# A change to a kernel

A Trainium2 kernel in raw Bass. Each change is traced through the code before it is run; then its result is given, and at the end why.

## The inputs

From the reference program:

~~~python
kernel_name = 'mk_flamingo_gated_d2_seqx_r8_72f58e'
~~~

The reference program's inputs, by name, type and shape:

~~~text
x: float32 [8, 128, 512]
ctx_4096: float32 [8, 128, 512]
mask_SxS2_bk0: bool [128, 128]
g_xattn: float32 [2]
g_ffn: float32 [2]
L0_ffn_lora_A: float32 [8, 16, 512]
L0_ffn_lora_B: float32 [8, 512, 16]
L0_ffn_W: float32 [512, 512]
L0_ffn_bias: float32 [512]
L0_ffn_lora_weights: float32 [8]
L1_xattn_w_q: float32 [512, 512]
L1_xattn_w_k: float32 [128, 512]
L1_xattn_w_v: float32 [128, 512]
L1_xattn_w_out: float32 [512, 512]
L1_ffn_A: float32 [64, 16, 512]
L1_ffn_B: float32 [64, 512, 16]
L1_ffn_Wr: float32 [64, 512]
~~~

## The kernel

This version passes the check below. Parts that the changes do not touch are left out, as marked.

~~~python
from contextlib import ExitStack
import numpy as np
import concourse.bass as bass
from concourse import mybir
F32 = mybir.dt.float32
BF16 = mybir.dt.bfloat16
F32R = mybir.dt.float32r
ALU = mybir.AluOpType
ACT = mybir.ActivationFunctionType
AX = mybir.AxisListType.X
B, S, D = 8, 128, 512
P = 128
C = D // P
PAIRS = B // 2
EPS = 1e-5
DELAYS = 9
TAKEN = -2.0 ** 127
# ... lines 18 to 20 left out
HEADS, GROUPS, DH = 32, 8, 16
HPG = HEADS // GROUPS
PAIRS_G = GROUPS // 2
VW = DH + 1
SLOTS = (0, 1, 0), (0, 0, 1)
TOP_ROW = 3 * 32
STACK = TOP_ROW + 4
EXPERTS, TOPK, RANK = 64, 16, 16
# ... lines 29 to 56 left out
MATS = list(transform_matrices())
def flamingo_kernel(nc, x, ctx_in, mask, mask_t, gates, w_base, lora_a, lora_b, lora_w, bias, wq, wk, wv, wo,
                    moe_a, moe_b, w_router, mats, parity, out):
    with ExitStack() as st:
        def sb(name, shape, dt=F32):
            return st.enter_context(nc.sbuf_tensor(name, shape, dt))
        def sem(name):
            return st.enter_context(nc.semaphore(name))
        def sems(name):
            return [sem(f"{name}{u}") for u in (0, 1)]
        X = sb("X", [P, B, D])
        stats = sb("stats", [P, B, 2])
        rstd = sb("rstd", [P, B])
        ident = sb("ident", [P, P])[:]
        ident_bf = sb("ident_bf", [P, P], BF16)
        mask_u8 = sb("mask_u8", [P, 2, S], mybir.dt.uint8)
        never = sb("never", [P, 2, S], BF16)
        par = sb("par", [P, 4])
        g_in = sb("g_in", [P, 4])
        tg = sb("tg", [P, 4])
        WQ = sb("WQ", [P, 2, C, D], F32R)
        WK = sb("WK", [P, 2, C, P], F32R)
        WV = sb("WV", [P, 2, C, P], F32R)
        WO = sb("WO", [P, 2, C, D], F32R)
        raw = sb("raw", [P, 4 * D])
        zero_eps = sb("zero_eps", [P, 2])
        neg_half = sb("neg_half", [P, 1])
        ctx_s = sb("ctx_s", [P, 2, D])
        xn = sb("xn", [P, 2, D])
# ... lines 86 to 90 left out
        def sb1(name, shape, dt=F32):
            return early.enter_context(nc.sbuf_tensor(name, shape, dt))
        M = sb1("M", [P, len(MATS), S])
        mat = {n: M[:, k, :] for k, n in enumerate(MATS)}
        W0 = sb1("W0", [P, C, D])
        W0p = sb1("W0p", [P, 2, C, D], F32R)
        xT2 = sb1("xT2", [P, 2, 2, C, P], F32R)
        xn2 = sb1("xn2", [P, 2, D])
        LA = sb1("LA", [P, D])
# ... lines 100 to 105 stand in the diff
        spec = [[products[:, u, k, :] for k in range(4)] for u in (0, 1)]
        x_plus_bias = [spectra[:, u, 0, :] for u in (0, 1)]
        less = sb1("less", [P, 2, 2, C, S + FILL])
        expc = sb1("expc", [P, 2, C, S])
        kept = sb1("kept", [P, 2, C, S])
        wts = sb1("wts", [P, 2, C, S])
        wT = sb1("wT", [P, 2, D])
        top9 = sb1("top9", [P, 2, C, DELAYS])
        nxt = sb1("nxt", [P, 2, C, 8])
        ninth = sb1("ninth", [P, 2, C, 8])
        ntop = sb1("ntop", [P, 2, C])
        vals = sb1("vals", [P, 2, C, DELAYS])
        vsum = sb1("vsum", [P, 2, 2, C])
        early.close()
        MA = sb("MA", [P, 2, C, KR], F32R)
        MB = sb("MB", [P, 2, KC, D], F32R)
        WR = sb("WR", [P, 2, C, EXPERTS], F32R)
        cT = sb("cT", [P, C, 2, 2, P], F32R)
        qp = sb("qp", [P, 2, 2, HPG, S], F32R)
        kp = sb("kp", [P, 2, 2, 2, S], F32R)
        kf = sb("kf", [P, 2, 2, S])
        qst = sb("qst", [P, 2, PAIRS_G, D], F32R)
# ... lines 128 to 131 left out
        ET = sb("ET", [P, 4, HPG, S])
# ... lines 133 to 138 left out
        re, rk, G = (ctx_s[:, :, k * EXPERTS:(k + 1) * EXPERTS] for k in (2, 3, 4))
        rt = ctx_s[:, :, 5 * EXPERTS:5 * EXPERTS + 16].rearrange("p u (k e) -> p u k e", k=2)
        rs = ctx_s[:, :, 5 * EXPERTS + 16:5 * EXPERTS + 20]
        q_turn = nc.dram_tensor("q_turn", (P, 2, 2, HPG * S), F32, kind="Internal").ap()
# ... lines 143 to 150 stand in the diff
        bn_done = [sem(f"bn_done{p}") for p in range(4)]
        mv_done = [sem(f"mv_done{p}") for p in range(4)]
        stats_done = [sem(f"stats_done{p}") for p in range(4)]
        rstd_done = [sem(f"rstd_done{p}") for p in range(4)]
        normed = [sem(f"normed{p}") for p in range(4)]
        x_new = [sems(f"x_new{p}_") for p in range(4)]
        a_mm, cyc_mm, cT_mm = sem("a_mm"), sem("cyc_mm"), sems("cT_mm")
        half_mm, cyc_twice, half_twice = sems("half_mm"), sems("cyc_twice"), sems("half_twice")
        cyc_out, half_out = sem("cyc_out"), sem("half_out")
        corr_prod, corr_mm = sem("corr_prod"), sem("corr_mm")
        top8, neg_top, less8, next8, ninth_set = (sem(n) for n in ("top8", "neg_top", "less8", "next8", "ninth_set"))
        less9, kept_mask, vals_sub, vals_exp = (sem(n) for n in ("less9", "kept_mask", "vals_sub", "vals_exp"))
        exp_c, vals_sum, inv_sum, w_built = (sem(n) for n in ("exp_c", "vals_sum", "inv_sum", "w_built"))
        wt_mm, wt_out, we_mm, wo_mm, spec_prod, inv_mm = (sem(n) for n in ("wt_mm", "wt_out", "we_mm", "wo_mm", "spec_prod", "inv_mm"))
        lora_mm, lora_folded, w0_high, w0_low = (sem(n) for n in ("lora_mm", "lora_folded", "w0_high", "w0_low"))
        x_bias = sem("x_bias")
        xT_mm = [sem(f"xT_mm{p}") for p in range(4)]
        xT_high = [sem(f"xT_high{p}") for p in range(4)]
        xT_low = [sem(f"xT_low{p}") for p in range(4)]
        y_mm = sem("y_mm")
        cT_high, cT_low, q_mm, q_high, q_low, k_mm, v_mm, k_set, k_high, k_low, v_set = (
            sem(n) for n in ("cT_high", "cT_low", "q_mm", "q_high", "q_low", "k_mm", "v_mm", "k_set", "k_high", "k_low", "v_set"))
        ones_set = sem("ones_set")
        stacked, maxima_in = sems("stacked"), sems("maxima_in")
        q_away, k_away = sem("q_away"), sem("k_away")
        score_mm, row_max, mT_mm, mT_high, mT_low = (sem(n) for n in ("score_mm", "row_max", "mT_mm", "mT_high", "mT_low"))
        less_mm, probs, av_mm = (sem(n) for n in ("less_mm", "probs", "av_mm"))
        inv_den, att_set, aT_mm, aT_high, aT_low, o_mm = (
            sem(n) for n in ("inv_den", "att_set", "aT_mm", "aT_high", "aT_low", "o_mm"))
        r_mm, h_mm, r_top, r_less, r_top2, r_less2, r_neg, r_exp, r_kept, r_sum, r_inv, gate_set = (
            sem(n) for n in ("r_mm", "h_mm", "r_top", "r_less", "r_top2", "r_less2", "r_neg", "r_exp",
# ... lines 182 to 193 stand in the diff
        MAX_BANKS = 8
        MAX_FIRST = 4
        MAX_STEPS = 0, 1
        MAX_TURN = 3
# ... lines 198 to 214 stand in the diff
                sp.dma_start(B2s[u][1:HALF], B2s[u][HALF + 1:S]).then_inc(cyc_twice[u], 16)
                sp.dma_start(B2s[u][0:1], ctx_in[b, S - 1:S]).then_inc(cyc_twice[u], 16)
                sp.wait_ge(half_out, 2 * b + 2)
                sp.dma_start(C1s[u][HALF:S], C1s[u][0:HALF]).then_inc(half_twice[u], 16)
                sp.dma_start(C2s[u][0:HALF], C2s[u][HALF:S]).then_inc(half_twice[u], 16)
            with sp.Fori(0, PAIRS - 1) as i:
                for u in (0, 1):
                    both_halves(2 * i + u, u)
                    sp.dma_start(ctx_s[:, u, :], ctx_in[2 * i + u + 2]).then_inc(ctx_ld[u], 16)
            for u in (0, 1):
                both_halves(B - 2 + u, u)
# ... lines 226 to 235 stand in the diff
                        after_group(u)
                    for slot, part in enumerate(SLOTS[0]):
                        sp.dma_start(qst[32 * slot:32 * slot + 32, u, :, :].bitcast(F32),
                                     q_turn.rearrange("(r p) w u n -> w u p r n", p=32)[part, u]).then_inc(stacked[u], 16)
                    if u == 0:
                        sp.wait_ge(k_away, 16 * pair + 16)
                    for slot, part in enumerate(SLOTS[1]):
                        sp.dma_start(kst[32 * slot:32 * slot + 32, u, :, :, :].rearrange("p r e n -> p r (e n)").bitcast(F32),
                                     k_turn.rearrange("(r p) w u n -> w u p r n", p=32)[part, u]).then_inc(stacked[u], 16)
            def maxima(i, u):
                sp.wait_ge(mT_low, 2 * i + u + 1)
                for e in (0, 1):
                    for part in (0, 1):
                        row = TOP_ROW + 2 * e + part
                        sp.dma_start(qst[row:row + 1, u, :, :].rearrange("p r (j n) -> p (r j) n", j=HPG).bitcast(F32),
# ... lines 251 to 253 left out
            with sp.Fori(0, PAIRS - 1) as i:
                for u in (0, 1):
                    sp.wait_ge(cT_mm[u], i + 1)
                    sp.dma_start(ctx_s[:, u, :], ctx_in[2 * i + u + 2]).then_inc(ctx_ld[u], 16)
                maxima(i, 1)
                stack(i + 1, lambda u: sp.wait_ge(less_mm, STEPS * i + GROUPS * (u + 1)))
                maxima(i + 1, 0)
            maxima(PAIRS - 1, 1)
            with sp.Fori(0, PAIRS) as i:
                for u in (0, 1):
                    sp.wait_ge(x_new[3][u], i + 2)
                    sp.dma_start(out[2 * i + u], X[:, 2 * i + u, :]).then_inc(stored, 16)
            sp.wait_ge(stored, 16 * B)
        @block.gpsimd
        def _(pool):
# ... lines 269 to 271 left out
            g.memset(neg_half[:], -0.5).then_inc(consts_set, 1)
            g.memset(less[:], STAND_IN).then_inc(consts_set, 1)
            g.memset(ninth[:], STAND_IN).then_inc(consts_set, 1)
            pool.wait_ge(consts_set, 5)
            def inverse_std(p, b, u):
# ... lines 277 to 290 stand in the diff
                if gate is not None:
                    g.tensor_scalar(w, w, tg[:, gate:gate + 1], factor, ALU.mult, ALU.mult).then_inc(raw_scaled, 1)
                    pool.wait_ge(raw_scaled, scales + 1)
                g.tensor_copy(parts[:, 0], w).then_inc(raw_high, 1)
                pool.wait_ge(raw_high, n + 1)
                g.tensor_tensor(parts[:, 1], w, parts[:, 0].bitcast(F32), ALU.subtract).then_inc(raw_split, 1)
            pool.wait_ge(tanh_done, 1)
            pool.wait_ge(lora_in, 16 * 5)
            g.tensor_scalar(lw[:, 1:2], lw[:, 0:1], tg[:, 1:2], 2.0, ALU.mult, ALU.mult).then_inc(scaled, 1)
            pool.wait_ge(scaled, 1)
# ... lines 301 to 314 stand in the diff
            with pool.Fori(0, PAIRS) as i:
                for u in (0, 1):
                    pool.wait_ge(x_new[1][u], i + 1)
                    pool.wait_ge(consts_set, 5)
                    g.tensor_tensor(x_plus_bias[u], X[:, 2 * i + u, :], BI[:], ALU.add).then_inc(x_bias, 1)
                for u in (0, 1):
# ... lines 321 to 327 stand in the diff
                    inverse_std(3, 2 * i + u, u)
        @block.scalar
# ... lines 330 to 336 stand in the diff
            act.dma_start(W0[:], w_base).then_inc(lora_in, 16)
            act.dma_start(LA[:], lora_a).then_inc(lora_in, 16)
            act.dma_start(LB[:], lora_b).then_inc(lora_in, 16)
            act.dma_start(lw[:, 0:1], lora_w).then_inc(lora_in, 16)
            act.dma_start(BI[:], bias).then_inc(lora_in, 16)
            act.wait_ge(gate_in, 16)
            a.activation(tg[:], g_in[:], ACT.Tanh).then_inc(tanh_done, 1)
            def copy(dst, src):
                return a.activation(dst, src, ACT.Copy)
            def spectra_out(b, u, i):
                k = 4 * u
                act.wait_ge(cyc_mm, b + 1)
                copy(B1s[u][0:HALF + 1], bank[0:HALF + 1, k + 3, :]).then_inc(cyc_out, 1)
                copy(B2s[u][HALF:S], bank[HALF:S, k + 3, :]).then_inc(cyc_out, 1)
# ... lines 351 to 356 stand in the diff
                act.wait_ge(less8, C * b + C)
                for c in range(C):
                    a.activation(expc[:, u, c, :], bank[:, k + 0, c * S:(c + 1) * S], ACT.Exp,
# ... lines 360 to 362 left out
            def weights_turned(b, u):
                act.wait_ge(wt_mm, b + 1)
                copy(wT[:, u, :], bank[:, 4 * u + 2, :]).then_inc(wt_out, 1)
# ... lines 366 to 368 left out
            with act.Fori(0, PAIRS - 1) as i:
                for u in (0, 1):
                    b = 2 * i + u
                    weights_turned(b, u)
# ... lines 373 to 385 stand in the diff
                elif item == "c":
                    act.wait_ge(cT_mm[n], pair + 1)
                    copy(cT[:, :, 0, n, :], o.rearrange("p (c n) -> p c n", c=C)).then_inc(cT_high, 1)
                elif item == "q":
                    act.wait_ge(q_mm, 2 * pair + n + 1)
                    for u in (0, 1):
                        copy(qp[:, 0, u, 2 * n:2 * n + 2, :],
                             o.rearrange("p (j u n) -> p j u n", j=2, u=2)[:, :, u, :]).then_inc(q_high, 1)
                elif item == "k":
                    act.wait_ge(k_set, 2 * pair + 2)
# ... lines 396 to 402 stand in the diff
                    turned_high(2 * i + u + 1, 1 - u)
            for b in range(B // 2, B):
                if b + 1 < B:
                    turned_high(b + 1, 1 - b % 2)
                for item in FIRST[b]:
                    ahead_high(0, *item)
            def experts_high(b, u):
                act.wait_ge(xT_mm[3], b + 1)
                copy(xT[:, u, 0, :, :], bank[:, 4 * u, :]).then_inc(xT_high[3], 1)
# ... lines 412 to 418 left out
            def attention(i, ahead):
                for s in range(STEPS):
# ... lines 421 to 423 left out
                    a.activation(ET[:, s % 4, :, :], bank[:, LESS_RING[s % 2], :], ACT.Exp,
# ... lines 425 to 429 left out
                    if s == 12:
                        act.wait_ge(aT_mm, 2 * i + 1)
                        copy(aT[:, 0, 0, :, :], bank[:, SPARE, :]).then_inc(aT_high, 1)
# ... lines 433 to 435 left out
                copy(aT[:, 1, 0, :, :], bank[:, SPARE, :]).then_inc(aT_high, 1)
# ... lines 437 to 441 left out
            with act.Fori(0, PAIRS - 1) as i:
                attention(i, True)
            attention(PAIRS - 1, False)
            def turned_gated_high(b, u):
                for q in (0, 1):
                    act.wait_ge(hT_mm, 2 * b + q + 1)
                    copy(hT[u][:, 0, 4 * q:4 * q + 4, :], bank[:, 4 * u + q, :]).then_inc(hT_high, 1)
            with act.Fori(0, PAIRS - 1) as i:
# ... lines 450 to 454 left out
            experts_high(B - 1, 1)
            turned_gated_high(B - 2, 0)
            router_exp(B - 1, 1)
            turned_gated_high(B - 1, 1)
        @block.vector
        def _(dve):
# ... lines 461 to 463 left out
            def token_stats(p, b, u):
                settle()
                v.bn_stats(bn[:, u, :], X[:, b, :]).then_inc(bn_done[p], 1)
# ... lines 467 to 470 left out
                v.tensor_tensor(stats[:, b, :], mv[:, u, :], zero_eps[:], ALU.add).then_inc(stats_done[p], 1)
            def low(dst, whole, high):
                return v.tensor_tensor(dst, whole, high.bitcast(F32), ALU.subtract)
            def normalise(p, b, u):
                dve.wait_ge(rstd_done[p], b + 1)
# ... lines 476 to 500 stand in the diff
                settle()
                for c in range(C):
                    v.max(top9[:, u, c, 0:8], corr[:, c, :]).then_inc(top8, 1)
                dve.wait_ge(top8, C * b + C)
                v.tensor_scalar(ntop[:, u, :], top9[:, u, :, 0], -1.0, None, ALU.mult).then_inc(neg_top, 1)
                for c in range(C):
                    v.match_replace(less[:, u, 0, c, 0:S], top9[:, u, c, 0:8], corr[:, c, :], TAKEN).then_inc(less8, 1)
# ... lines 508 to 515 left out
                v.tensor_tensor(vals[:, u, :, :], top9[:, u, :, :],
                                ntop[:, u, :].unsqueeze(2).broadcast_to([P, C, DELAYS]), ALU.add).then_inc(vals_sub, 1)
            def delay_weights(b, u):
                dve.wait_ge(vals_sub, b + 1)
                settle()
                for c in range(C):
                    v.match_replace(less[:, u, 1, c, :], ninth[:, u, c, :], less[:, u, 0, c, :], TAKEN).then_inc(less9, 1)
                dve.wait_ge(less9, C * b + C)
                v.tensor_scalar(kept[:, u, :, :], less[:, u, 1, :, 0:S], TAKEN, None, ALU.is_equal).then_inc(kept_mask, 1)
# ... lines 525 to 531 left out
                for c in range(C):
                    v.scalar_tensor_tensor(wts[:, u, c, :], expc[:, u, c, :], vsum[:, u, 1, c:c + 1],
                                           kept[:, u, c, :], ALU.mult, ALU.mult).then_inc(w_built, 1)
            def delay_products(b, u, i):
                k = 4 * u
                dve.wait_ge(we_mm, b + 1)
                v.tensor_tensor(spec[u][0], bank[:, k + 3, :], B1s[u], ALU.mult).then_inc(spec_prod, 1)
                v.tensor_tensor(spec[u][1], bank[:, k + 3, :], B2s[u], ALU.mult).then_inc(spec_prod, 1)
                dve.wait_ge(wo_mm, b + 1)
                dve.wait_ge(half_twice[u], 32 * i + 32)
                v.tensor_tensor(spec[u][2], bank[:, k + 1, :], C1s[u], ALU.mult).then_inc(spec_prod, 1)
                v.tensor_tensor(spec[u][3], bank[:, k + 1, :], C2s[u], ALU.mult).then_inc(spec_prod, 1)
            def add_delayed(b, u, i):
                dve.wait_ge(inv_mm, b + 1)
                v.scalar_tensor_tensor(X[:, b, :], bank[:, 4 * u, :], tg[:, 0:1], X[:, b, :],
                                       ALU.mult, ALU.add).then_inc(x_new[0][u], 1)
# ... lines 548 to 584 stand in the diff
                elif item == "c":
                    dve.wait_ge(cT_high, 2 * pair + n + 1)
                    low(cT[:, :, 1, n, :], o.rearrange("p (c n) -> p c n", c=C), cT[:, :, 0, n, :]).then_inc(cT_low, 1)
                elif item == "q":
                    dve.wait_ge(q_high, 4 * pair + 2 * n + 2)
                    js = slice(2 * n, 2 * n + 2)
                    for u in (0, 1):
                        last = low(qp[:, 1, u, js, :], o.rearrange("p (j u n) -> p j u n", j=2, u=2)[:, :, u, :],
                                   qp[:, 0, u, js, :])
                    last.then_inc(q_low, 1)
                elif item == "k":
                    dve.wait_ge(k_mm, pair + 1)
                    for e in (0, 1):
                        v.tensor_scalar(kf[:, :, e, :], o[:, 0:2 * S].rearrange("p (u n) -> p u n", u=2), par[:, e:e + 1], None,
                                        ALU.mult).then_inc(k_set, 1)
                    values(pair, 0)
                    dve.wait_ge(k_high, pair + 1)
                    low(kp[:, 1, :, :, :], kf[:], kp[:, 0, :, :, :]).then_inc(k_low, 1)
            def values(pair, u):
# ... lines 604 to 611 stand in the diff
                for e in (0, 1):
                    rows = slice(TOP_ROW, STACK)
                    v.tensor_copy(kst[rows, u, :, e, :],
                                  par[rows, 2 + e:3 + e].unsqueeze(2).broadcast_to([4, PAIRS_G, S])).then_inc(ones_set, 1)
            with dve.Fori(0, PAIRS // 2) as i:
                for u in (0, 1):
                    b = 2 * i + u
                    turned_low(b + 1, 1 - u)
                    normalise(1, b + 2, u)
                    add_feed_forward(b, u, i)
            for u in (0, 1):
                normalise(2, u, u)
            for b in range(B // 2, B):
                if b + 1 < B:
                    turned_low(b + 1, 1 - b % 2)
                if b + 2 < B:
                    normalise(1, b + 2, b % 2)
                add_feed_forward(b, b % 2, b // 2)
                for item in FIRST[b]:
                    ahead_low(0, *item)
            values(0, 1)
            def experts_low(b, u):
                dve.wait_ge(xT_high[3], b + 1)
                low(xT[:, u, 1, :, :], bank[:, 4 * u, :], xT[:, u, 0, :, :]).then_inc(xT_low[3], 1)
            def choose_experts(b, u):
# ... lines 637 to 641 left out
                v.tensor_scalar(rs[:, u, 0:1], rt[:, u, 0, 0:1], -1.0, None, ALU.mult).then_inc(r_neg, 1)
                v.match_replace(rl[:, u, 0, :], rt[:, u, 0, :], s, TAKEN).then_inc(r_less, 1)
# ... lines 644 to 735 left out
            with dve.Fori(0, PAIRS - 1) as i:
                attention(i, True)
            attention(PAIRS - 1, False)
            def turned_gated_low(b, u):
                for q in (0, 1):
                    dve.wait_ge(hT_high, 2 * b + q + 1)
                    low(hT[u][:, 1, 4 * q:4 * q + 4, :], bank[:, 4 * u + q, :], hT[u][:, 0, 4 * q:4 * q + 4, :]).then_inc(hT_low, 1)
            def add_experts(b, u):
                dve.wait_ge(e_mm, b + 1)
                v.tensor_tensor(X[:, b, :], bank[:, 4 * u + 2, :], X[:, b, :], ALU.add).then_inc(x_new[3][u], 1)
            def experts_step(b, u, steps_left=2):
                experts_low(b + 1, 1 - u)
                turned_gated_low(b, u)
                if steps_left > 1:
                    normalise(3, b + 2, u)
# ... lines 751 to 753 left out
            with dve.Fori(0, PAIRS - 1) as i:
                for u in (0, 1):
                    experts_step(2 * i + u, u)
            experts_step(B - 2, 0, steps_left=1)
            turned_gated_low(B - 1, 1)
            add_experts(B - 1, 1)
        @block.tensor
        def _(pe):
            t = nc.tensor
            def mm(o, l, r, start=True, stop=True):
                return t.matmul(o, l, r, start=start, stop=stop)
            def mm3(o, l, r, start=True, stop=True):
                mm(o, l[0], r[0], start, False)
                mm(o, l[0], r[1], False, False)
                return mm(o, l[1], r[0], False, stop)
            def transposes(o, src):
# ... lines 770 to 776 stand in the diff
                if read is not None:
                    pe.wait_ge(spec_prod, read)
                mm(bank[:, k + 3, :], mat["FA"], c_in).then_inc(cyc_mm, 1)
                mm(bank[:, k + 1, :], mat["FL"], c_in).then_inc(half_mm[u], 1)
                pe.wait_ge(normed[0], b + 1)
                mm(bank[:, k + 2, :], mat["FA"], xn[:, u, :]).then_inc(a_mm, 1)
            def correlate(b, u, i):
                pe.wait_ge(x_new[0][u], i + 1)
                pe.wait_ge(corr_prod, 2 * b + 2)
                for c in range(C):
                    cs = slice(c * P, (c + 1) * P)
                    mm(bank[:, 4 * u, cs], spec[u][0][:, cs], mat["G1"], stop=False)
                    last = mm(bank[:, 4 * u, cs], spec[u][1][:, cs], mat["G2"], start=False)
                last.then_inc(corr_mm, 1)
# ... lines 791 to 796 stand in the diff
                pe.wait_ge(cyc_out, 2 * b + 2)
                pe.wait_ge(half_out, 2 * b + 2)
                pe.wait_ge(wt_out, b + 1)
                mm(bank[:, k + 3, :], mat["FA"], wT[:, u, :]).then_inc(we_mm, 1)
                mm(bank[:, k + 1, :], mat["FO"], wT[:, u, :]).then_inc(wo_mm, 1)
            def delayed_sum(b, u):
                for n, name in enumerate(("H1", "H2", "J1", "J2")):
                    pe.wait_ge(spec_prod, 4 * b + n + 1)
                    last = mm(bank[:, 4 * u, :], mat[name], spec[u][n], start=n == 0, stop=n == 3)
                last.then_inc(inv_mm, 1)
            def correlate_step(b, u, i, last_steps=False):
                weight_spectra(b, u)
                correlate(b + 1, 1 - u, i + u)
                if not last_steps:
                    spectra(b + 2, u, i + 1, read=4 * b + 4)
# ... lines 812 to 817 stand in the diff
                    correlate_step(2 * i + u, u, i)
# ... lines 819 to 857 stand in the diff
                            last = mm3(o[:, j * 2 * S:(j + 1) * 2 * S], [WQ[:, w, c, js] for w in (0, 1)],
                                       [xT3[:, c, w, :, :] for w in (0, 1)], c == 0, c == C - 1)
                    last.then_inc(q_mm, 1)
                elif item == "k":
                    pe.wait_ge(cT_low, 2 * pair + 2)
                    values_mm(o, 0)
                    for c in range(C):
                        last = mm3(o[:, 0:2 * S], [WK[:, w, c, :] for w in (0, 1)], [cT[:, c, w, :, :] for w in (0, 1)],
                                   c == 0, c == C - 1)
                    last.then_inc(k_mm, 1)
                elif item == "v":
                    pe.wait_ge(q_low, 2 * pair + 2)
                    values_mm(o, 1)
            def values_mm(o, u):
                for c in range(C):
                    last = mm3(o[:, (2 + u) * S:(3 + u) * S], [cT[:, c, w, u, :] for w in (0, 1)],
                               [WV[:, w, c, :] for w in (0, 1)], c == 0, c == C - 1)
                last.then_inc(v_mm, 1)
            with pe.Fori(0, PAIRS // 2) as i:
                for u in (0, 1):
                    turned(2 * i + u + 1, 1 - u)
                    feed_forward(2 * i + u, u, i)
            pe.wait_ge(raw_split, N_ATTN)
            for b in range(B // 2, B):
                if b + 1 < B:
                    turned(b + 1, 1 - b % 2)
                feed_forward(b, b % 2, b // 2)
                for item in FIRST[b]:
                    ahead_mm(0, *item)
            pe.wait_ge(ready_bf, 2)
            pe.wait_ge(ones_set, 6)
            attn_rows = slice(0, STACK)
            def scores_for_max(i, u, banks):
                b = 2 * i + u
                for n in banks:
# ... lines 893 to 903 left out
                    for jl in (0, 1):
                        j = 2 * half + jl
                        last = mm(o[:, jl * 256:(jl + 1) * 256], qst[0:TOP_ROW, u, r, j * P:(j + 1) * P],
# ... lines 907 to 924 left out
            def attend(i, s):
# ... lines 926 to 929 left out
                for j in range(HPG):
                    at = (g % 4 * HPG + j) * VW
                    last = mm(bank[:, AV_BANK[g // 4], at:at + VW], ET[:, s % 4, j, :], vx[:, u, g, :])
# ... lines 933 to 940 left out
            def output_projection(i, u, chunks=range(C)):
                pe.wait_ge(aT_low, 2 * i + u + 1)
                for c in chunks:
                    last = mm3(bank[:, SPARE, :], [aT[:, u, w, c, :] for w in (0, 1)], [WO[:, w, c, :] for w in (0, 1)],
# ... lines 945 to 947 left out
            def turned_input(b, u):
                pe.wait_ge(normed[3], b + 1)
                transposes(bank[:, 4 * u, :], xn[:, u, :]).then_inc(xT_mm[3], 1)
            def router_mm(b, u):
                pe.wait_ge(xT_low[3], b + 1)
                for c in range(C):
                    last = mm3(bank[:, 4 * u + 1, 0:EXPERTS], [xT[:, u, w, c, :] for w in (0, 1)],
                               [WR[:, w, c, :] for w in (0, 1)], c == 0, c == C - 1)
                last.then_inc(r_mm, 1)
            def experts_in(b, u, i):
                pe.wait_ge(x_new[3][u], i + 1)
                for q in (0, 1):
                    for c in range(C):
                        last = mm3(bank[:, 4 * u + 2 + q, :], [xT[:, u, w, c, :] for w in (0, 1)],
                                   [MA[:, w, c, q * D:(q + 1) * D] for w in (0, 1)], c == 0, c == C - 1)
                    last.then_inc(h_mm, 1)
            def attention(i, ahead):
                scores_for_max(i, 1, range(MAX_FIRST))
                for s in range(STEPS):
# ... lines 967 to 973 left out
                    if ahead and s in AHEAD:
                        ahead_mm(i + 1, *AHEAD[s], after_maxima=2 * i + 1)
# ... lines 976 to 983 left out
                else:
                    turned_input(0, 0)
                turned_attention(i, 1)
# ... lines 987 to 993 stand in the diff
                    scores_for_max(i + 1, 0, (4, 5))
                output_projection(i, 1, range(C // 2, C))
                if ahead:
# ... lines 997 to 1002 left out
            with pe.Fori(0, PAIRS - 1) as i:
                attention(i, True)
            attention(PAIRS - 1, False)
            def turned_gated(b, u):
                hf = hg[u].rearrange("p k r -> p (k r)")
                for q in (0, 1):
                    pe.wait_ge(hg_set, 2 * b + q + 1)
                    transposes(bank[:, 4 * u + q, :], hf[:, q * D:(q + 1) * D]).then_inc(hT_mm, 1)
            def experts_out(b, u):
                for c in range(KC):
                    if c % C == 0:
                        pe.wait_ge(hT_low, 2 * b + c // C + 1)
                    last = mm3(bank[:, 4 * u + 2, :], [hT[u][:, w, c, :] for w in (0, 1)], [MB[:, w, c, :] for w in (0, 1)],
                               c == 0, c == KC - 1)
                last.then_inc(e_mm, 1)
# ... lines 1018 to 1023 left out
            pe.wait_ge(x_new[2][1], PAIRS + 1)
            with pe.Fori(0, PAIRS - 1) as i:
                for u in (0, 1):
                    experts_step(2 * i + u, u, i)
            experts_step(B - 2, 0, PAIRS - 1)
            turned_gated(B - 1, 1)
            experts_out(B - 1, 1)
def kernel(x, ctx_4096, mask_SxS2_bk0, g_xattn, g_ffn, L0_ffn_lora_A, L0_ffn_lora_B, L0_ffn_W, L0_ffn_bias,
# ... lines 1032 to 1040 left out
    wq = asnp(L1_xattn_w_q).reshape(GROUPS, HPG, DH, D).transpose(1, 0, 2, 3).reshape(D, D).T
# ... lines 1042 to 1068 left out
~~~

## The check

Each version is built for the chip and then run in the instruction-level simulator with its race detector on. The run must end, and the outputs must be finite and agree with the reference within bounds. A version can fail by a data race, a semaphore race, a deadlock, NaN or inf, wrong values, a read of memory that it has not written, or a refusal by the build. The simulator fills memory that was never written with NaN and refuses most reads of bytes that still belong to an earlier tile. The race detector takes semaphore waits and drains, with what follows from them, as order. Queue order serves between TensorE's matmuls and transposes, except in the row-tile case below; on another engine it does not order a compute instruction's write after an earlier compute instruction's read, whatever the distance. It also counts as data races, when nothing orders them, two engines on one PSUM bank and 32-partition quadrant, reads included; two matmuls from different row tiles of one tiling mode into one bank and quadrant; and two Pool instructions in which different Q7 cores both read or both write the same 16 partitions, the cores being counted from each operand's start partition. A wait on an engine's compute instruction covers its earlier compute instructions. Most reads of SBUF or PSUM bytes last written under another tensor's name are refused, padding included.

## Change 1, to the kernel above

~~~diff
--- before.py
+++ after.py
@@ -100,6 +100,9 @@
         LB = sb1("LB", [P, D])
         lw = sb1("lw", [P, 2])
         BI = sb1("BI", [P, D])
+        x_spec = sb1("x_spec", [P, 2, D])
+        raw_attn = [sb1(f"raw_attn{n}", [P, C, w])[:] for n, w in enumerate((D, P, P))]
+        raw_attn += [raw.rearrange("p (c n) -> p c n", c=C)]
         spectra = sb1("spectra", [P, 2, 4, D])
         products = sb1("products", [P, 2, 4, D])
         B1s, B2s, C1s, C2s = ([spectra[:, u, k, :] for u in (0, 1)] for k in range(4))
@@ -143,8 +146,10 @@
         k_turn = nc.dram_tensor("k_turn", (P, 2, 2, 2 * S), F32, kind="Internal").ap()
         bank = st.enter_context(nc.psum_tensor("bank", [P, 8, D], F32))
         x_in, ctx_ld = [sem(f"x_in{b}") for b in range(B)], sems("ctx_ld")
+        rest_in = sem("rest_in")
         mats_in, gate_in, mask_in = sem("mats_in"), sem("gate_in"), sem("mask_in")
         lora_in = sem("lora_in")
+        attn_in, attn_high, x_spec_out = sem("attn_in"), sem("attn_high"), sem("x_spec_out")
         raw_in, raw_scaled, raw_high, raw_split = (sem(n) for n in ("raw_in", "raw_scaled", "raw_high", "raw_split"))
         consts_set, tanh_done, scaled = sem("consts_set"), sem("tanh_done"), sem("scaled")
         ready_bf = sem("ready_bf")
@@ -182,12 +187,13 @@
                              "r_kept", "r_sum", "r_inv", "gate_set"))
         hg_set, hT_mm, hT_high, hT_low, e_mm, stored = (
             sem(n) for n in ("hg_set", "hT_mm", "hT_high", "hT_low", "e_mm", "stored"))
-        staged = [(wq, WQ, None, 1.0), (wk, WK, None, 1.0), (wv, WV, None, 1.0), (wo, WO, 2, 1.0)]
-        N_ATTN = len(staged)
-        staged += [(w_router, WR, None, 1.0)]
+        attn_weights = (wq, WQ), (wk, WK), (wv, WV), (wo, WO)
+        N_ATTN = len(attn_weights)
+        staged = [(w_router, WR, None, 1.0)]
         staged += [(moe_a[:, c:c + 2, :], MA[:, :, c:c + 2, :], None, 1.0) for c in range(0, C, 2)]
         staged += [(moe_b[:, c:c + 4, :], MB[:, :, c:c + 4, :], 3, 2.0) for c in range(0, KC, 4)]
-        FIRST = {4: (("c", 0), ("x", 0), ("c", 1)), 5: (("x", 1), ("q", 0)), 6: (("q", 1), ("k", 0)), 7: (("v", 1),)}
+        FIRST = {4: (("c", 0), ("c", 1), ("x", 0), ("x", 1)), 5: (("k", 0), ("q", 0)), 6: (("q", 1),), 7: (("v", 1),)}
+        LORA_BANK = 3, 1, 2, 3
         RING, INPUT_BANK, LESS_RING, AV_BANK, SPARE = (0, 1), 2, (3, 4), (5, 6), 7
         TURNED_MAX = INPUT_BANK, SPARE
         STEPS = 2 * GROUPS
@@ -198,17 +204,25 @@
         AHEAD = {1: ("c", 0), 3: ("x", 0), 4: ("c", 1), 5: ("x", 1), 7: ("q", 0), 9: ("q", 1), 11: ("k", 0), 13: ("v", 1)}
         AHEAD_BANK = {("x", 0): INPUT_BANK, ("x", 1): INPUT_BANK, ("c", 0): INPUT_BANK, ("c", 1): INPUT_BANK,
                       ("q", 0): RING[0], ("q", 1): RING[1], ("k", 0): INPUT_BANK, ("v", 1): RING[1]}
+        FIRST_BANK = {**AHEAD_BANK, ("c", 1): RING[1], ("x", 0): RING[0], ("x", 1): LESS_RING[0]}
+        def input_bank(pair, item, n):
+            first = isinstance(pair, int) and pair == 0
+            return bank[:, (FIRST_BANK if first else AHEAD_BANK)[item, n], :]
         block = st.enter_context(nc.Block())
         @block.sync
         def _(sp):
             for u in (0, 1):
                 for p in range(4):
                     sp.sem_inc(x_new[p][u], 1)
-            sp.dma_start(M[:], mats).then_inc(mats_in, 16)
+            sp.dma_start(M[:, 0:2, :], mats[:, 0:2, :]).then_inc(mats_in, 16)
             for u in (0, 1):
                 sp.dma_start(ctx_s[:, u, :], ctx_in[u]).then_inc(ctx_ld[u], 16)
-            for b in range(B):
+                sp.dma_start(X[:, u, :], x[u]).then_inc(x_in[u], 16)
+            sp.dma_start(M[:, 2:, :], mats[:, 2:, :]).then_inc(rest_in, 16)
+            for b in range(2, B):
                 sp.dma_start(X[:, b, :], x[b]).then_inc(x_in[b], 16)
+            for n, (src, _) in enumerate(attn_weights):
+                sp.dma_start(raw_attn[n], src).then_inc(attn_in, 16)
             def both_halves(b, u):
                 sp.wait_ge(cyc_out, 2 * b + 2)
                 sp.dma_start(B1s[u][HALF + 1:S], B1s[u][1:HALF]).then_inc(cyc_twice[u], 16)
@@ -226,10 +240,10 @@
             for u in (0, 1):
                 sp.dma_start(ctx_s[:, u, :], ctx_in[u]).then_inc(ctx_ld[u], 16)
             def stack(pair, after_group):
+                sp.wait_ge(k_low, pair + 1)
+                sp.dma_start(k_turn, kp[:].rearrange("p w u e n -> p w u (e n)").bitcast(F32)).then_inc(k_away, 16)
                 sp.wait_ge(q_low, 2 * pair + 2)
                 sp.dma_start(q_turn, qp[:].rearrange("p w u j n -> p w u (j n)").bitcast(F32)).then_inc(q_away, 16)
-                sp.wait_ge(k_low, pair + 1)
-                sp.dma_start(k_turn, kp[:].rearrange("p w u e n -> p w u (e n)").bitcast(F32)).then_inc(k_away, 16)
                 sp.wait_ge(q_away, 16 * pair + 16)
                 for u in (0, 1):
                     if after_group:
@@ -277,14 +291,24 @@
                 pool.wait_ge(stats_done[p], b + 1)
                 pool.wait_ge(consts_set, 5)
                 g.tensor_tensor(rstd[:, bass.ds(b, 1)], stats[:, b, 1:2], neg_half[:], ALU.pow).then_inc(rstd_done[p], 1)
-            for b in range(B):
-                pool.wait_ge(stats_done[0], b + 1)
-                g.tensor_tensor(rstd[:, b:b + 1], stats[:, b, 1:2], neg_half[:], ALU.pow).then_inc(rstd_done[0], 1)
+            def correlation_products(b, u, i):
+                pool.wait_ge(x_spec_out, b + 1)
+                pool.wait_ge(cyc_twice[u], 48 * i + 48)
+                for n, Bs in enumerate((B1s[u], B2s[u])):
+                    g.tensor_tensor(spec[u][n], x_spec[:, u, :], Bs, ALU.mult).then_inc(corr_prod, 1)
+            for b in (0, 1):
+                inverse_std(0, b, b)
+            correlation_products(0, 0, 0)
+            for b in range(2, B - 2):
+                inverse_std(0, b, b % 2)
+            correlation_products(1, 1, 0)
+            for b in range(B - 2, B):
+                inverse_std(0, b, b % 2)
             def split(n):
                 src, parts, gate, factor = staged[n]
                 w = raw[:, 0:src.shape[1] * src.shape[2]].rearrange("p (c n) -> p c n", c=src.shape[1])
                 if n:
-                    pool.wait_ge(raw_split, n)
+                    pool.wait_ge(raw_split, N_ATTN + n)
                 pool.dma_start(w, src).then_inc(raw_in, 16)
                 scales = sum(x[2] is not None for x in staged[:n])
                 pool.wait_ge(raw_in, 16 * (n + 1))
@@ -301,14 +325,22 @@
             g.tensor_scalar(LB[:], LB[:], lw[:, 1:2], 1.0, ALU.mult, ALU.mult).then_inc(scaled, 1)
             g.tensor_scalar(W0[:], W0[:], tg[:, 1:2], 1.0, ALU.mult, ALU.mult).then_inc(scaled, 1)
             g.tensor_scalar(BI[:], BI[:], tg[:, 1:2], 1.0, ALU.mult, ALU.mult).then_inc(scaled, 1)
-            for n in range(N_ATTN):
-                split(n)
-            with pool.Fori(0, PAIRS) as i:
-                for u in (0, 1):
-                    inverse_std(1, 2 * i + u, u)
+            pool.wait_ge(attn_in, 16 * N_ATTN)
+            g.tensor_scalar(raw_attn[3], raw_attn[3], tg[:, 2:3], 1.0, ALU.mult, ALU.mult).then_inc(scaled, 1)
+            with pool.Fori(0, PAIRS - 1) as i:
+                for u in (0, 1):
+                    b = 2 * i + u
+                    pool.wait_ge(inv_mm, b + 1)
+                    correlation_products(b + 2, u, i + 1)
+                    inverse_std(1, b, u)
+            for n, (_, parts) in enumerate(attn_weights):
+                pool.wait_ge(attn_high, n + 1)
+                g.tensor_tensor(parts[:, 1], raw_attn[n], parts[:, 0].bitcast(F32), ALU.subtract).then_inc(raw_split, 1)
+            inverse_std(1, B - 2, 0)
             for c in range(C):
                 pool.wait_ge(w0_high, c + 1)
                 g.tensor_tensor(W0p[:, 1, c, :], W0[:, c, :], W0p[:, 0, c, :].bitcast(F32), ALU.subtract).then_inc(w0_low, 1)
+            inverse_std(1, B - 1, 1)
             pool.wait_ge(scaled, 4)
             pool.wait_ge(x_new[0][0], PAIRS + 1)
             pool.wait_ge(x_new[0][1], PAIRS + 1)
@@ -321,7 +353,7 @@
                     inverse_std(2, 2 * i + u, u)
             for u in (0, 1):
                 pool.wait_ge(x_new[1][u], PAIRS + 1)
-            for n in range(N_ATTN, len(staged)):
+            for n in range(len(staged)):
                 split(n)
             with pool.Fori(0, PAIRS) as i:
                 for u in (0, 1):
@@ -330,7 +362,7 @@
         def _(act):
             a = nc.scalar
             act.dma_start(g_in[:], gates).then_inc(gate_in, 16)
-            act.dma_start(ident, mats[:, MATS.index("ID"), :]).then_inc(mats_in, 16)
+            act.dma_start(ident, mats[:, MATS.index("ID"), :]).then_inc(rest_in, 16)
             act.dma_start(mask_u8[:, 0, :], mask).then_inc(mask_in, 16)
             act.dma_start(mask_u8[:, 1, :], mask_t).then_inc(mask_in, 16)
             act.dma_start(par[:], parity).then_inc(mask_in, 16)
@@ -351,6 +383,8 @@
                 act.wait_ge(half_mm[u], i + 1)
                 copy(C1s[u][0:HALF], bank[0:HALF, k + 1, :]).then_inc(half_out, 1)
                 copy(C2s[u][HALF:S], bank[HALF:S, k + 1, :]).then_inc(half_out, 1)
+                act.wait_ge(a_mm, b + 1)
+                copy(x_spec[:, u, :], bank[:, k + 2, :]).then_inc(x_spec_out, 1)
             def weights(b, u):
                 k = 4 * u
                 act.wait_ge(neg_top, b + 1)
@@ -373,13 +407,16 @@
                     spectra_out(b + 2, u, i + 1)
                     weights(b + 1, 1 - u)
             weights_turned(B - 2, 0)
+            act.wait_ge(scaled, 5)
+            for n, (_, parts) in enumerate(attn_weights):
+                copy(parts[:, 0], raw_attn[n]).then_inc(attn_high, 1)
             weights(B - 1, 1)
             weights_turned(B - 1, 1)
             for c in range(C):
                 act.wait_ge(lora_folded, c + 1)
                 copy(W0p[:, 0, c, :], W0[:, c, :]).then_inc(w0_high, 1)
             def ahead_high(pair, item, n):
-                o = bank[:, AHEAD_BANK[item, n], :]
+                o = input_bank(pair, item, n)
                 if item == "x":
                     act.wait_ge(xT_mm[2], 2 * pair + n + 1)
                     copy(xT3[:, :, 0, n, :], o.rearrange("p (c n) -> p c n", c=C)).then_inc(xT_high[2], 1)
@@ -396,7 +433,7 @@
                     copy(kp[:, 0, :, :, :], kf[:]).then_inc(k_high, 1)
             def turned_high(b, u):
                 act.wait_ge(xT_mm[1], b + 1)
-                copy(xT2[:, u, 0, :, :], bank[:, 4 + u, :]).then_inc(xT_high[1], 1)
+                copy(xT2[:, u, 0, :, :], bank[:, 6 + u, :]).then_inc(xT_high[1], 1)
             turned_high(0, 0)
             with act.Fori(0, PAIRS // 2) as i:
                 for u in (0, 1):
@@ -476,25 +513,15 @@
                 v.tensor_scalar((xn2 if p == 1 else xn)[:, u, :], X[:, b, :], stats[:, b, 0:1], rstd[:, bass.ds(b, 1)],
                                 ALU.subtract, ALU.mult).then_inc(normed[p], 1)
             dve.wait_ge(consts_set, 5)
-            for b in range(B):
-                if 2 <= b < 4:
-                    normalise(0, b - 2, b - 2)
+            dve.wait_ge(rest_in, 32)
+            dve.wait_ge(mask_in, 48)
+            def first_stats(b):
                 dve.wait_ge(x_in[b], 16)
                 v.bn_stats(bn[:, b % 2, :], X[:, b, :]).then_inc(bn_done[0], 1)
                 dve.wait_ge(bn_done[0], b + 1)
                 v.bn_aggr(mv[:, b % 2, :], bn[:, b % 2, :]).then_inc(mv_done[0], 1)
                 dve.wait_ge(mv_done[0], b + 1)
                 v.tensor_tensor(stats[:, b, :], mv[:, b % 2, :], zero_eps[:], ALU.add).then_inc(stats_done[0], 1)
-            dve.wait_ge(mats_in, 32)
-            v.tensor_copy(ident_bf[:], ident).then_inc(ready_bf, 1)
-            dve.wait_ge(mask_in, 48)
-            v.tensor_scalar(never[:], mask_u8[:], 0.0, TAKEN, ALU.is_equal, ALU.mult).then_inc(ready_bf, 1)
-            def correlation_products(b, u, i):
-                k = 4 * u
-                dve.wait_ge(a_mm, b + 1)
-                dve.wait_ge(cyc_twice[u], 48 * i + 48)
-                v.tensor_tensor(spec[u][0], bank[:, k + 2, :], B1s[u], ALU.mult).then_inc(corr_prod, 1)
-                v.tensor_tensor(spec[u][1], bank[:, k + 2, :], B2s[u], ALU.mult).then_inc(corr_prod, 1)
             def pick_nine(b, u):
                 corr = bank[:, 4 * u, :].rearrange("p (c s) -> p c s", c=C)
                 dve.wait_ge(corr_mm, b + 1)
@@ -548,37 +575,50 @@
                 dve.wait_ge(x_new[0][u], i + 2)
                 token_stats(1, b, u)
             def correlate_step(b, u, i, last_steps=False):
-                correlation_products(b + 1, 1 - u, i + u)
                 if not last_steps:
                     normalise(0, b + 2, u)
                 delay_products(b, u, i)
                 pick_nine(b + 1, 1 - u)
                 delay_weights(b + 1, 1 - u)
                 add_delayed(b, u, i)
-            correlation_products(0, 0, 0)
+            for b in (0, 1):
+                first_stats(b)
+            for u in (0, 1):
+                normalise(0, u, u)
+            for b in range(2, B - 2):
+                first_stats(b)
             pick_nine(0, 0)
+            for b in range(B - 2, B):
+                first_stats(b)
             delay_weights(0, 0)
             with dve.Fori(0, PAIRS - 1) as i:
                 for u in (0, 1):
                     correlate_step(2 * i + u, u, i)
             correlate_step(B - 2, 0, PAIRS - 1, last_steps=True)
+            def fold(c):
+                dve.wait_ge(scaled, 3)
+                dve.wait_ge(lora_mm, c + 1)
+                v.tensor_tensor(W0[:, c, :], bank[:, LORA_BANK[c], :], W0[:, c, :], ALU.add).then_inc(lora_folded, 1)
+            for c in range(C - 1):
+                fold(c)
             delay_products(B - 1, 1, PAIRS - 1)
-            dve.wait_ge(scaled, 3)
-            for c in range(C):
-                dve.wait_ge(lora_mm, c + 1)
-                v.tensor_tensor(W0[:, c, :], bank[:, c, :], W0[:, c, :], ALU.add).then_inc(lora_folded, 1)
+            fold(C - 1)
+            for u in (0, 1):
+                normalise(1, u, u)
             add_delayed(B - 1, 1, PAIRS - 1)
+            v.tensor_copy(ident_bf[:], ident).then_inc(ready_bf, 1)
+            v.tensor_scalar(never[:], mask_u8[:], 0.0, TAKEN, ALU.is_equal, ALU.mult).then_inc(ready_bf, 1)
             def turned_low(b, u):
                 dve.wait_ge(xT_high[1], b + 1)
-                low(xT2[:, u, 1, :, :], bank[:, 4 + u, :], xT2[:, u, 0, :, :]).then_inc(xT_low[1], 1)
+                low(xT2[:, u, 1, :, :], bank[:, 6 + u, :], xT2[:, u, 0, :, :]).then_inc(xT_low[1], 1)
             def add_feed_forward(b, u, i):
                 dve.wait_ge(x_bias, b + 1)
                 dve.wait_ge(y_mm, b + 1)
-                v.tensor_tensor(X[:, b, :], bank[:, 6 + u, :], x_plus_bias[u], ALU.add).then_inc(x_new[1][u], 1)
+                v.tensor_tensor(X[:, b, :], bank[:, 4 + u, :], x_plus_bias[u], ALU.add).then_inc(x_new[1][u], 1)
                 dve.wait_ge(x_new[1][u], i + 2)
                 token_stats(2, b, u)
             def ahead_low(pair, item, n):
-                o = bank[:, AHEAD_BANK[item, n], :]
+                o = input_bank(pair, item, n)
                 if item == "x":
                     dve.wait_ge(xT_high[2], 2 * pair + n + 1)
                     low(xT3[:, :, 1, n, :], o.rearrange("p (c n) -> p c n", c=C), xT3[:, :, 0, n, :]).then_inc(xT_low[2], 1)
@@ -604,8 +644,6 @@
                 dve.wait_ge(v_mm, 2 * pair + u + 1)
                 v.tensor_copy(vx[:, u, :, 0:DH], bank[:, AHEAD_BANK["kv"[u], u], (2 + u) * S:(3 + u) * S]
                               .rearrange("p (g w) -> p g w", w=DH)).then_inc(v_set, 1)
-            for u in (0, 1):
-                normalise(1, u, u)
             turned_low(0, 0)
             for u in (0, 1):
                 v.memset(vx[:, u, :, DH:VW], 1.0).then_inc(ones_set, 1)
@@ -770,7 +808,7 @@
                 for c in range(C):
                     last = t.transpose(o[:, c * P:(c + 1) * P], src[:, c * P:(c + 1) * P], ident)
                 return last
-            pe.wait_ge(mats_in, 32)
+            pe.wait_ge(mats_in, 16)
             def spectra(b, u, i, read=None):
                 k, c_in = 4 * u, ctx_s[:, u, :]
                 pe.wait_ge(ctx_ld[u], 16 * i + 16)
@@ -791,6 +829,7 @@
             def weight_spectra(b, u):
                 k = 4 * u
                 pe.wait_ge(w_built, C * b + C)
+                pe.wait_ge(x_spec_out, b + 1)
                 for c in range(C):
                     last = t.transpose(bank[:, k + 2, c * P:(c + 1) * P], wts[:, u, c, :], ident)
                 last.then_inc(wt_mm, 1)
@@ -812,6 +851,7 @@
                 delayed_sum(b, u)
             for u in (0, 1):
                 spectra(u, u, 0)
+            pe.wait_ge(rest_in, 32)
             correlate(0, 0, 0)
             with pe.Fori(0, PAIRS - 1) as i:
                 for u in (0, 1):
@@ -819,39 +859,45 @@
             correlate_step(B - 2, 0, PAIRS - 1, last_steps=True)
             pe.wait_ge(lora_in, 16 * 5)
             pe.wait_ge(scaled, 3)
-            pe.wait_ge(x_new[0][0], PAIRS + 1)
-            for c in range(C):
-                mm(bank[:, c, :], LA[:, c * P:(c + 1) * P], LB[:]).then_inc(lora_mm, 1)
+            def low_rank(c):
+                mm(bank[:, LORA_BANK[c], :], LA[:, c * P:(c + 1) * P], LB[:]).then_inc(lora_mm, 1)
+            for c in range(C - 1):
+                low_rank(c)
             weight_spectra(B - 1, 1)
+            pe.wait_ge(lora_folded, 1)
+            low_rank(C - 1)
             delayed_sum(B - 1, 1)
             def turned(b, u):
                 pe.wait_ge(normed[1], b + 1)
-                transposes(bank[:, 4 + u, :], xn2[:, u, :]).then_inc(xT_mm[1], 1)
+                transposes(bank[:, 6 + u, :], xn2[:, u, :]).then_inc(xT_mm[1], 1)
             def feed_forward(b, u, i):
                 pe.wait_ge(x_new[1][u], i + 1)
                 pe.wait_ge(xT_low[1], b + 1)
                 for c in range(C):
-                    last = mm3(bank[:, 6 + u, :], [xT2[:, u, w, c, :] for w in (0, 1)],
+                    last = mm3(bank[:, 4 + u, :], [xT2[:, u, w, c, :] for w in (0, 1)],
                                [W0p[:, w, c, :] for w in (0, 1)], c == 0, c == C - 1)
                 last.then_inc(y_mm, 1)
+            turned(0, 0)
             pe.wait_ge(x_new[0][1], PAIRS + 1)
-            turned(0, 0)
             pe.wait_ge(w0_low, C)
             def ahead_mm(pair, item, n, after_maxima=None):
-                o = bank[:, AHEAD_BANK[item, n], :]
+                o = input_bank(pair, item, n)
                 if item == "x":
                     pe.wait_ge(normed[2], 2 * pair + n + 1)
-                    pe.wait_ge(cT_low, 2 * pair + n + 1)
+                    if after_maxima is not None:
+                        pe.wait_ge(cT_low, 2 * pair + n + 1)
                     transposes(o, xn[:, n, :]).then_inc(xT_mm[2], 1)
                 elif item == "c":
                     pe.wait_ge(ctx_ld[n], 16 * pair + 16 * PAIRS + 16)
-                    if n == 1:
+                    if after_maxima is not None and n == 1:
                         pe.wait_ge(xT_low[2], 2 * pair + 1)
                     elif after_maxima is not None:
                         pe.wait_ge(mT_low, after_maxima)
                     transposes(o, ctx_s[:, n, :]).then_inc(cT_mm[n], 1)
                 elif item == "q":
                     pe.wait_ge(xT_low[2], 2 * pair + 2)
+                    if n == 1:
+                        pe.wait_ge(cT_low, 2 * pair + 2)
                     for j in (0, 1):
                         js = slice((2 * n + j) * P, (2 * n + j + 1) * P)
                         for c in range(C):
@@ -987,7 +1033,7 @@
                 if ahead:
                     scores_for_max(i + 1, 0, (2, 3))
                 else:
-                    pe.wait_ge(raw_split, len(staged))
+                    pe.wait_ge(raw_split, N_ATTN + len(staged))
                     router_mm(0, 0)
                 output_projection(i, 1, range(C // 2))
                 if ahead:
~~~

### Trace

1. Hunks in order.
 - Early SBUF gains `x_spec`, three `raw_attn` tensors and a view of `raw`, all ahead of `spectra`.
 - New semaphores are `rest_in`, `attn_in`, `attn_high` and `x_spec_out`.
 - `staged` loses the four attention weights; `FIRST`, `LORA_BANK` and `FIRST_BANK` change.
 - SP splits the `M` load, loads `raw_attn`, and turns k before q in `stack`.
 - Pool takes `correlation_products` from DVE and subtracts from `raw_attn`; `split` waits on `N_ATTN + n`.
 - ACT copies bank k+2 to `x_spec` and makes the high parts.
 - DVE reorders its first stats and `fold`.
 - PE moves `turned` to banks 6+u and `feed_forward` to 4+u, interleaves `low_rank`, and changes the ahead waits.

2. First loads. `mats_in` now gets 16 from SP and PE waits for 16. `rest_in` gets 16 from SP and 16 from ACT's `ident`, and is awaited at 32 before `correlate(0, 0, 0)`. `spectra` needs FA and FL inside `M[:, 0:2]`; the order of `MATS` is left out, so this stays undecided.

3. Products on Pool. GpSimd cannot reach PSUM, but its operands are `x_spec` and `spectra` in SBUF, so they are legal. Could `x_spec[0]` be overwritten for b=2 while Pool reads it for b=0? ACT waits `a_mm` 3. PE's `spectra(2)` waits `spec_prod` 4, from `delay_products(0)`, which follows `pick_nine(0)`, `corr_mm` 1 and `corr_prod` 2. That chain covers the Pool reads, and B1s/B2s with them. `spec[0][0]` for b=2 is written after `inv_mm` 1, so the reads of `delayed_sum(0)` are done. For the last trip i=2, u=1, b=5, Pool waits `inv_mm` 6 and makes product 7; PE reaches `delayed_sum(5)` after `correlate(6)`, whose product was made in the u=0 trip. No cycle appears.

4. Bank k+2. PE overwrites it by transposes after the new `pe.wait_ge(x_spec_out, b + 1)`, so ACT's read is ordered.

5. Lora banks. `low_rank(0..2)` writes banks 3, 1, 2 after `delayed_sum(6)`, which waited `spec_prod` 28, covering DVE's reads of 3 and 1. Bank 2 was copied before `wt_out` 7. `low_rank(3)` reuses bank 3 after `lora_folded` 1. DVE does folds 0..2, `delay_products(7)`, then fold 3; PE issues in the matching order. `turned(0, 0)` writes bank 6 after `wt_out` 8; `feed_forward(0)` writes bank 4 after `x_new[0][1]` 5. All close.

6. Weights. `scaled` reaches 5 with the Pool scaling of `raw_attn[3]`; ACT waits for 5. Is `raw` reloaded by `split(0)` while Pool or ACT still reads it? `split(0)` follows `x_new[1][u]` 5, which needs `y_mm` 7 and 8. PE issues those after `pe.wait_ge(raw_split, N_ATTN)`, value 4, and each `raw_split` follows `attn_high`. Ordered.

7. The early tensors are freed by `early.close()`, and later names take the same bytes. The insertion ahead of `spectra` shifts it. Which early names are still alive when late names are first written? `W0p`, `xT2`, `xn2`, `BI` and `x_plus_bias`, the last being `spectra[:, u, 0, :]`, are used through b=7. `cT`, `qp` and `kp` are written from `FIRST[4]` on.

8. Bytes per partition from the early base. `M` has 10 names seen in use (FA, FL, FO, G1, G2, H1, H2, J1, J2, ID), or 5120. `W0` 8192, `W0p` 16384, `xT2` 8192, `xn2` 4096, `LA` and `LB` 4096, `lw` 8 and `BI` 2048 bring the sum to 48136. Before the change `spectra` began there, and its u=1 slice 0 covered 56328 to 58376. Now `x_spec` adds 4096 and `raw_attn` adds 8192 + 2048 + 2048, so `spectra` begins near 64520. `x_plus_bias[1]` covers 72712 to 74760.

9. Late side. `MB` halves use `KC` in steps of 4, and `hg` has 2·D columns, so KR = 1024 and KC = 8. `MA` is 2·4·1024·4 = 32768, `MB` 2·8·512·4 = 32768, `WR` 2048: 67584. `cT` is 4·2·2·128·4 = 8192, covering 67584 to 75776. The old `x_plus_bias[1]` fell in `MB`, which Pool fills only after `x_new[1]` reaches 5. The new one falls inside `cT`. Does the unseen length of `MATS` matter? Even with `M` empty the slice begins near 67592, already past `WR`; a longer `M` moves it within `cT` or into `qp`. Alignment of `lw` changes tens of bytes only.

10. Is that overlap ordered? Pool writes `x_plus_bias[1]` for b=5 after `x_new[1][1]` 3, that is, after feed-forward 3. DVE reads it in `add_feed_forward(5, 1, 2)`. In `FIRST[4]` the items c0 and c1 come right after b=4. ACT's copy into `cT[:, :, 0, n, :]` waits `cT_mm`, and PE's transpose follows `feed_forward(4)`, which waits only `x_new[1][0]` 3 and `xT_low[1]` 5. Offsets 5128 to 7176 of `cT` include c=3, w=0, n=0 at 6144 to 6656, so ACT's first copy writes there. Pool's write for b=5 and ACT's copy share no semaphore chain: PE does not wait `x_bias`, and DVE's wait for `x_bias` 6 comes in step b=5, later than item c0. DVE's `low(cT...)` writes the w=1 part, also unordered with Pool. DVE's later read of `x_plus_bias[1]` then finds bytes of `cT`, and Pool's b=7 write can damage `cT`.

11. `raw_attn` itself ends near 64520, below `cT`, and is read before `raw_split` 4, so it adds no fault. `FIRST_BANK`: c1 in bank 1, x0 in bank 0 and x1 in bank 3 are free in the feed-forward phase. Bank 2 holds c0 and is reused by k0 after `cT_low` 2; bank 0 goes to q0 after `xT_low[2]` 2, bank 1 to q1 after `cT_low` 2. These close.

12. Forecast: the semaphores and banks balance. The shifted `spectra` puts the live `x_plus_bias[1]` under `cT`, and unordered writes by Pool and ACT to the same bytes are met first. The refused read under another name, and wrong values, rank behind that race.

Verdict before the run: it fails with a data race (chance of passing: 10 in 100).

### Result

The version failed with a data race.

~~~text
RaceCondition: Single-core race (core 0)
WRITE(cT) without proper synchronization with prior op WRITE(spectra) which is Pool instruction #65, but this WRITE is only synchronized with Pool instructions through #60.
Prior Instruction I-449 :  PL TensorTensor out=[dt.float32@spectra_set+2048:[[4096, 128], [1, 512]]] in=[dt.float32@X_set:R[Pool_tmp_456][[4096, 128], [1, 512]], dt.float32@BI_set:[[512, 128], [1, 512]]] op=AluOpType.add  update:S[x_bias]++1
Current Instruction I-718 : ACT Activation wait:S[cT_mm0]>=1 out=[dt.float32r@cT_set:[[2048, 128], [512, 4], [1, 128]]] in=[dt.float32@bank_set+1024:[[4096, 128], [1, 512]], 0, 1, 0] func=ActivationFunctionType.Copy  update:S[cT_high]++1
~~~

## Trying a fix

Steps 8 to 10 found it: `spectra_set+2048` is `x_plus_bias[1]`, Pool #65 its `x_bias` add, I-718 the first `cT` copy from bank 2. A repair must return `spectra` to its old offset; placing the new tensors directly behind it does so without moving `products`.

~~~diff
--- before.py
+++ after.py
@@ -101,8 +101,8 @@
         lw = sb1("lw", [P, 2])
         BI = sb1("BI", [P, D])
+        spectra = sb1("spectra", [P, 2, 4, D])
         x_spec = sb1("x_spec", [P, 2, D])
         raw_attn = [sb1(f"raw_attn{n}", [P, C, w])[:] for n, w in enumerate((D, P, P))]
         raw_attn += [raw.rearrange("p (c n) -> p c n", c=C)]
-        spectra = sb1("spectra", [P, 2, 4, D])
         products = sb1("products", [P, 2, 4, D])
         B1s, B2s, C1s, C2s = ([spectra[:, u, k, :] for u in (0, 1)] for k in range(4))
~~~

`x_plus_bias[1]` returns to about 56328, under `MB`, filled only after `x_new[1]` reaches 5. `raw_attn` likely moves to 68616 through 80904, under `cT` and `qp`; their first writes follow PE's wait for `raw_split` 4, after the last Pool and ACT reads. The early total and all offsets from `products` on stay. The left-out attention code could still hide a second fault, but the printed chains close, so a pass is likely. Chance of passing: 86 in 100.

The patched version passed the check.

The pass confirms that giving `spectra` its old place removes the race, and no second fault showed; the patched version was not run on a chip. The patch cures the fault by moving one allocation: it adds no wait and gives up no part of the change. The byte offsets rest on left-out lines and are confirmed only as far as the overlap. The old offset is not the only cure, although the try says that a repair must return `spectra` to it: for this fault any place serves where the later tensors on the bytes of each `x_plus_bias` slice are written only after that slice's last read.

## Why change 1 failed

The deciding rule is the check's: two engines' writes to the same bytes need an order that follows from semaphore waits or drains. The Trainium skill's architecture page calls unsynchronised access to the same memory a real hazard, so a chip could corrupt either tensor; not run.

Before the change the live slice lay under `MB`. Pool's `split` fills that tensor only behind its waits for both `x_new[1]` semaphores at `PAIRS + 1`, after the slice's last read.

The trace in hindsight. The forecast was right. Step 10 decided it, on the sums of steps 8 and 9, which recount correctly. Step 8 rested on ten matrices and step 9 on KR = 1024 and KC = 8, all inferred, since the lines that set them are left out; the message confirms the overlap, not the exact offsets. Step 2 left the order of `MATS` undecided; the patched version loads `M[:, 0:2, :]` the same way and passes, which settles it for the simulator. The refused read and wrong values that step 12 ranks behind the race would come from the same overlap, and the patched version lacks it.

To carry over. When tensors are inserted into a region whose bytes are later reused, recompute where they and each tensor behind them land, and check that every new tenant's writes to those bytes are ordered after the old tenant's last access.
